# A change to a kernel

A Trainium2 kernel in raw Bass. Each change is traced through the code before it is run; then its result is given, and at the end why.

## The inputs

From the reference program:

~~~python
kernel_name = 'mk_audio_tower_d1_tok_audfeat256_r4_011a84'
~~~

The reference program's inputs, by name, type and shape:

~~~text
x: float32 [8, 375, 64]
L0_tok_l_in_w: float32 [192, 64]
L0_tok_l_in_b: float32 [192]
L0_tok_l_out_w: float32 [64, 64]
L0_tok_l_out_b: float32 [64]
L0_tok_ln1_g: float32 [64]
L0_tok_ln1_b: float32 [64]
L0_tok_ff_w1: float32 [256, 64]
L0_tok_ff_b1: float32 [256]
L0_tok_ff_w2: float32 [64, 256]
L0_tok_ff_b2: float32 [64]
L0_tok_ln2_g: float32 [64]
L0_tok_ln2_b: float32 [64]
L0_tok_m_in_w: float32 [192, 64]
L0_tok_m_in_b: float32 [192]
L0_tok_m_out_w: float32 [64, 64]
L0_tok_m_out_b: float32 [64]
L0_attn_W_Q: float32 [64, 64]
L0_attn_W_K: float32 [64, 64]
L0_attn_W_V: float32 [64, 64]
L0_ffn_Wq_pk: float32 [64, 512]
L0_ffn_pk_keys: float32 [2, 64, 8, 32]
L0_ffn_Wq: float32 [64, 512]
L0_ffn_keys_table: float32 [32768, 64]
L0_ffn_values_table: float32 [32768, 64]
L0_ffn_Wo: float32 [512, 64]
~~~

## The kernel

This version passes the check below. Parts that the changes do not touch are left out, as marked.

~~~python
from contextlib import ExitStack
import concourse.bass as bass
from concourse import mybir
import numpy as np
ALU = mybir.AluOpType
ACT = mybir.ActivationFunctionType
AX = mybir.AxisListType
F32 = mybir.dt.float32
F16 = mybir.dt.float16
BF16 = mybir.dt.bfloat16
B, L, D = 8, 375, 64
NPAIR = B // 2
KSIZE = 32
LOUT = L - KSIZE + 1
NF = L // 2 + 1
S = NF + 1
XCH = 3
XROWS = L // XCH
H = 8
DH = D // H
QT = ((0, 95), (95, 94))
EPS = 1e-5
TT = ((0, 128), (128, 128), (256, 88))
NT = len(TT)
DFF = 4 * D
NKEY = 64
TOPK = 16
DKEY = 32
NCH = NKEY * NKEY // 128
NCAND = 100
NEG = -3.0e38
FAR = -30000.0
DELTA = 5e-7
CONST = {}
# ... lines 35 to 39 left out
NCONST = _at
WT = {}
# ... lines 42 to 46 left out
NWT = _at
BIAS = {n: i for i, n in enumerate(("bq1", "bk1", "bv1", "bo1", "g1", "b1", "fb1a", "fb1b", "fb2", "g2", "b2",
                                    "bq2", "bk2", "bv2", "bo2"))}
NBIAS = len(BIAS)
def audio_tower(nc, consts, xrows, xcols, weights, biases, pkw, wq, wo, tables, out):
    with ExitStack() as ctx:
        def sb(name, shape, dt=F32):
            return ctx.enter_context(nc.sbuf_tensor(name, shape, dt))
        ps = ctx.enter_context(nc.psum_tensor("ps", [128, 8, 512], F32))
# ... lines 56 to 61 left out
        def const(name):
            return cst[:, CONST[name][0]:CONST[name][1]]
        def weight(name):
            return wts[:, WT[name][0]:WT[name][1]]
        def bias(name):
            return bia[:, BIAS[name]:BIAS[name] + 1]
# ... lines 68 to 70 left out
def token_mixer(nc, ps, hT, const, weight, bias, epst, cst, wts, bia, consts, xrows, xcols, weights, biases):
    with ExitStack() as ctx:
        def sb(name, shape, dt=F32):
            return ctx.enter_context(nc.sbuf_tensor(name, shape, dt))
        def sem(name):
            return ctx.enter_context(nc.semaphore(name))
# ... lines 77 to 81 left out
        qT = sb("qT", [128, NPAIR, S])
# ... lines 83 to 88 left out
        P = sb("P", [95, 2, 4, S])
        Z = sb("Z", [95, 2, 4])
        rz = sb("rz", [95, 2, 4])
        PT = sb("PT", [95, 2, 2, 4 * 95])
# ... lines 93 to 116 left out
        exp_done, ptr_done, pt_ready, rz_ready = sem("exp_done"), sem("ptr_done"), sem("pt_ready"), sem("rz_ready")
# ... lines 118 to 128 left out
        ahead = (score_done, on_ready, oT_ready, pt_ready, ptr_done, rz_ready, exp_done, ot_mm)
        two = [slice(0, 2), slice(2, 4)]
        def bank2(b, width=S):
            return ps[:, b, 0:2 * width].rearrange("p (a s) -> p a s", a=2)
        with nc.Block() as block:
            @block.sync
            def _(sp_):
                for count in ahead:
                    sp_.sem_inc(count, 1)
                sp_.dma_start(xr[:, :, :].rearrange("p c n -> p (c n)"), xrows.rearrange("p c b d -> p (c b d)")).then_inc(s_x, 16)
                sp_.dma_start(cst[:, :], consts).then_inc(s_const, 16)
                sp_.dma_start(xT[:, :, :], xcols).then_inc(s_x, 16)
            @block.gpsimd
            def _(pool):
                pool.wait_ge(s_x, 32)
                nc.gpsimd.tensor_copy(src[:, :, 0:1], xT[:, :, L - 1:L]).then_inc(last_done, 1)
                pool.wait_ge(k_ready, 2)
                with pool.Fori(0, NPAIR) as p:
                    pool.wait_ge(score_done, 8 * p + 1)
                    nc.gpsimd.tensor_copy(kp[:, :], kT[:, bass.ds(p, 1), :].rearrange("p a s -> p (a s)")).then_inc(kp_ready, 1)
# ... lines 149 to 338 left out
            def _(dve):
                V = nc.vector
# ... lines 341 to 369 left out
                    def normalise(t):
                        qt, b2, hf = t // 4, (t // 2) % 2, t % 2
                        n = QT[qt][1]
                        dve.wait_ge(pv_done, 8 * p + t + 1)
                        if t % 4 == 0:
                            dve.wait_ge(ot_mm, 2 * p + t // 4 + 1)
                        V.tensor_tensor(On[0:n, 64 * b2 + 32 * hf:64 * b2 + 32 * hf + 32].rearrange("p (h d) -> p h d", h=4),
                                        ps[0:n, 6 + hf, 0:32].rearrange("p (h d) -> p h d", h=4),
                                        rz[0:n, hf, :, None].to_broadcast([n, 4, DH]), ALU.mult).then_inc(on_ready, 1)
# ... lines 379 to 475 left out
def retention(nc, ps, hT, x2T, epst, const, weight):
    with ExitStack() as ctx:
        def sb(name, shape, dt=F32):
            return ctx.enter_context(nc.sbuf_tensor(name, shape, dt))
        def sem(name):
            return ctx.enter_context(nc.semaphore(name))
# ... lines 482 to 495 left out
        def flat(a):
            return a.rearrange("p a s -> p (a s)")
        with nc.Block() as block:
# ... lines 499 to 555 left out
            def _(act):
                def deviations(k):
                    for p in range(NPAIR):
                        act.wait_ge(cen_done, NPAIR * k + p + 1)
                        nc.scalar.activation(sqr[:, p, :], cen[:, p, :], ACT.Square).then_inc(sqr_done, 1)
                    for p in range(NPAIR):
                        act.wait_ge(var_mm, NPAIR * k + p + 1)
                        nc.scalar.activation(rstd[:, p, :], ps[:, 4 + p, 0:LOUT], ACT.Sqrt, bias=epst[:, :]).then_inc(std_done, 1)
                deviations(0)
                for w in range(2):
                    for p in range(NPAIR):
                        act.wait_ge(raw_mm, NPAIR * w + p + 1)
                        nc.scalar.activation(raw[:, w, p, :], ps[:, 4 * w + p, 0:LOUT], ACT.Copy).then_inc(raw_ready, 1)
                for t, (t0, n) in enumerate(TT):
                    act.wait_ge(v_mm, t + 1)
                    nc.scalar.activation(rv[0:n, t, :], ps[0:n, t, :], ACT.Copy).then_inc(v_ready, 1)
                deviations(1)
            @block.gpsimd
            def _(pool):
                for w in range(2):
                    for p in range(NPAIR):
                        pool.wait_ge(raw_ready, NPAIR * w + p + 1)
                        if w == 1:
                            pool.wait_ge(rot_ready, p + 1)
                        nc.gpsimd.tensor_tensor(rcos[:, p, :], raw[:, w, p, :], const("cos"), ALU.mult).then_inc(cos_done, 1)
            @block.vector
            def _(dve):
                V = nc.vector
                def layer_norm(k):
                    for p in range(NPAIR):
                        dve.wait_ge(mean_mm, NPAIR * k + p + 1)
                        V.tensor_tensor(cen[:, p, :], hT[:, p, :], ps[:, p, 0:LOUT], ALU.subtract).then_inc(cen_done, 1)
                    for p in range(NPAIR):
                        dve.wait_ge(std_done, NPAIR * k + p + 1)
                        V.reciprocal(rstd[:, p, :], rstd[:, p, :]).then_inc(rstd_done, 1)
                        dve.wait_ge(rstd_done, NPAIR * k + p + 1)
                        V.tensor_tensor(x2T[:, p, :], cen[:, p, :], rstd[:, p, :], ALU.mult).then_inc(ln_done, 1)
                layer_norm(0)
                for w in range(2):
                    for p in range(NPAIR):
                        dve.wait_ge(rot_mm, NPAIR * w + p + 1)
                        dve.wait_ge(cos_done, NPAIR * w + p + 1)
                        V.tensor_tensor(raw[:, w, p, :], ps[:, 4 * w + p, 0:LOUT], const("sin"), ALU.mult).then_inc(sin_done, 1)
                        dve.wait_ge(sin_done, NPAIR * w + p + 1)
                        V.tensor_tensor(rqk[:, w, p, :], raw[:, w, p, :], rcos[:, p, :], ALU.add).then_inc(rot_ready, 1)
                def decay(b):
                    for t, (t0, n) in enumerate(TT):
                        dve.wait_ge(score_mm, NT * b + t + 1)
                        if b >= 2:
                            dve.wait_ge(ret_mm, b - 1)
                        V.tensor_tensor(dec[0:n, b % 2, t, 0:LOUT - t0], ps[0:n, 3 * (b % 2) + t, 0:LOUT - t0],
                                        const("decay")[0:n, 0:LOUT - t0], ALU.mult).then_inc(dec_ready, 1)
                def add(b):
                    rows = slice(64 * (b % 2), 64 * (b % 2) + 64)
                    dve.wait_ge(ret_mm, b + 1)
                    V.tensor_tensor(hT[rows, b // 2, :], hT[rows, b // 2, :], ps[rows, 6 + b % 2, 0:LOUT], ALU.add).then_inc(ret_done, 1)
                for b in range(B):
                    decay(b)
                    if b >= 1:
                        add(b - 1)
                add(B - 1)
                layer_norm(1)
def product_key_attention(nc, ps, hT, x2T, const, pkw, wq, wo, tables, out):
    with ExitStack() as ctx:
        def sb(name, shape, dt=F32):
            return ctx.enter_context(nc.sbuf_tensor("k_" + name, shape, dt))
        def sem(name):
            return ctx.enter_context(nc.semaphore("k_" + name))
        NDC = NCH // 2
        WINDOW = (0, 2, 3, 1)
        MID0, MID1 = 6, 7
        tab = sb("tab", [128, 2, NCH, 128])
        wqh = sb("wqh", [64, 2, D])
# ... lines 629 to 636 left out
        xs = sb("xs", [64, 2, LOUT])
# ... lines 638 to 648 left out
        aS = sb("aS", [128, NT, 2, 2, 32])
        spl = sb("spl", [128, NT, 5, 2, 32], F16)
        X = sb("X", [128, 2, 4, LOUT], F16)
        E = sb("E", [128, 2, 2, LOUT])
        W = sb("W", [128, 4, 2, LOUT])
        kvs = sb("kvs", [128, LOUT])
        kv = sb("kv", [128, NT, 128])
        kT = sb("kT", [64, LOUT])
        qT = sb("qT", [64, 2, LOUT])
        P = sb("P", [128, NT, LOUT])
        nmax = sb("nmax", [128, NT])
        zz = sb("zz", [128, NT])
        rz = sb("rz", [128, NT])
        PT = sb("PT", [128, NT, LOUT])
# ... lines 663 to 667 left out
        xs_ready, sim_mm, sim_ready, top_step, thr_ready, ecs_ready, z_done, rz_z, gain_ready = (
            sem("xs_ready"), sem("sim_mm"), sem("sim_ready"), sem("top_step"), sem("thr_ready"), sem("ecs_ready"),
            sem("z_done"), sem("rz_z"), sem("gain_ready"))
        a_step, low_step, high_ready, low_ready, x_mm, x_ready = (
            sem("a_step"), sem("low_step"), sem("high_ready"), sem("low_ready"), sem("x_mm"), sem("x_ready"))
        log_mm, e_done, w_done, main_done = sem("log_mm"), sem("e_done"), sem("w_done"), sem("main_done")
        kvs_ready, kvt_mm, kv_ready, kt_mm, kT_ready, q_mm, qT_ready = (
            sem("kvs_ready"), sem("kvt_mm"), sem("kv_ready"), sem("kt_mm"), sem("kT_ready"), sem("q_mm"), sem("qT_ready"))
        s_mm, nmax_done, p_done, rz_ready, pn_ready, pt_mm, pt_ready, pt1_ready = (
            sem("s_mm"), sem("nmax_done"), sem("p_done"), sem("prz_ready"), sem("pn_ready"), sem("ppt_mm"),
            sem("ppt_ready"), sem("pt1_ready"))
        o_mm, oT_ready, y_mm, y_done = sem("o_mm"), sem("poT_ready"), sem("y_mm"), sem("y_done")
        AHEAD = {q_mm: 1, gain_ready: 1, main_done: 4, kvs_ready: 1, y_done: 1}
        def ahead(s):
            return AHEAD[s]
        def wait_alone(eng, s, value):
            eng.wait_ge(s, value)
            eng.sem_inc(passed, 1)
        def rounds(eng, body):
            with eng.Fori(0, H // 2) as hh:
                for slot in range(2):
                    body.head(hh, slot)
                    with eng.Fori(0, NPAIR) as pair:
                        for par in range(2):
                            g = hh * 8 + pair + 4 * slot
                            i = hh * 16 + pair * 2 + (8 * slot + par)
                            body.item(i, slot, par, g, pair)
        with nc.Block() as block:
            @block.sync
            def _(sync):
                def load(slot, head):
                    if isinstance(head, int):
                        t, q = tables[head], wq[:, head, :]
                        sync.dma_start(tab[:, slot, :, :], t).then_inc(s_tab[slot], 16)
                        sync.dma_start(wqh[:, slot, :], q).then_inc(s_tab[slot], 16)
                    else:
                        sync.dma_start(tab[:, slot, :, :], tables[bass.ds(head, 1)].rearrange("a p c d -> p (a c) d")).then_inc(s_tab[slot], 16)
                        sync.dma_start(wqh[:, slot, :], wq[:, bass.ds(head, 1), :].rearrange("p a d -> p (a d)")).then_inc(s_tab[slot], 16)
                for s, n in AHEAD.items():
                    sync.sem_inc(s, n)
                sync.dma_start(pkw_sb[:, :, :].rearrange("p a b -> p (a b)"), pkw).then_inc(s_load, 16)
                sync.dma_start(wos[:, :, :], wo).then_inc(s_load, 16)
                load(0, 0)
                load(1, 1)
                with sync.Fori(0, H // 2 - 1) as hh:
                    for slot in range(2):
                        wait_alone(sync, main_done, hh * (16 * NDC) + (8 * NDC * (slot + 1) + ahead(main_done)))
                        wait_alone(sync, q_mm, hh * 16 + (8 * (slot + 1) + ahead(q_mm)))
                        load(slot, hh * 2 + (slot + 2))
            @block.tensor
            def _(pe):
                mm_, tr_ = nc.tensor.matmul, nc.tensor.transpose
                eye = const("eye")
                def similarities(n, par, head):
                    pe.wait_ge(xs_ready, n + 1)
                    for t, (t0, m) in enumerate(TT):
                        rhs = (wf[:, head, :, :] if isinstance(head, int) else wf[:, bass.ds(head, 1), :, :].rearrange("p a b k -> p (a b) k"))
                        mm = mm_(ps[0:m, MID0, 128 * t:128 * t + 128], xs[:, par, t0:t0 + m], rhs, start=True, stop=True)
                    mm.then_inc(sim_mm, 1)
                def turn_scores(n, r):
                    if r == 0:
                        pe.wait_ge(low_ready, n + 1)
                    else:
                        pe.wait_ge(x_ready, 2 * n + 1)
                    bank = ps[:, MID0, :].bitcast(F16)
                    for k in range(2):
                        for t, (t0, m) in enumerate(TT):
                            mm = tr_(bank[:, LOUT * k + t0:LOUT * k + t0 + m],
                                     spl[0:m, t, 2 * r + k:2 * r + k + 2, :, :].rearrange("p b x j -> p (b x j)"), eye16[0:m, 0:m])
                    mm.then_inc(x_mm, 1)
                def log_weights(i, par, d):
                    for k in range(2):
                        c = 2 * d + k
                        mm = mm_(ps[:, 2 * (d % 2) + k, 0:LOUT], sel[:, (c // 8) % 2, c % 8, :], X[:, par, c // 8, :], start=True, stop=True)
                    mm.then_inc(log_mm, 1)
                def table_sum(i, slot, par, d):
                    for k in range(2):
                        c = 2 * d + k
                        mm = mm_(ps[:, 4 + par, 0:LOUT], tab[:, slot, 8 * WINDOW[c // 8] + c % 8, :], W[:, d % 4, k, :], start=(c == 0), stop=(c == NCH - 1))
                    mm.then_inc(main_done, 1)
                def turn_kv(i):
                    pe.wait_ge(y_done, i + ahead(y_done))
                    pe.wait_ge(kvs_ready, i + (1 + ahead(kvs_ready)))
                    for t, (t0, m) in enumerate(TT):
                        mm = tr_(ps[0:m, MID1, 128 * t:128 * t + 128], kvs[:, t0:t0 + m], eye)
                    mm.then_inc(kvt_mm, 1)
                def turn_keys(i):
                    wait_alone(pe, kv_ready, i + 1)
                    for t, (t0, m) in enumerate(TT):
                        mm = tr_(ps[0:64, MID1, t0:t0 + m], kv[0:m, t, 0:64], eye[0:m, 0:m])
                    mm.then_inc(kt_mm, 1)
                def queries(i, slot, par):
                    wait_alone(pe, kT_ready, i + 1)
                    mm_(ps[0:64, MID1, 0:LOUT], wqh[:, slot, :], xs[:, par, :], start=True, stop=True).then_inc(q_mm, 1)
                def attention_scores(i, pj, last=False):
                    if last:
                        wait_alone(pe, kT_ready, i + 1)
                    else:
                        pe.wait_ge(sim_ready, i + 2)
                        pe.wait_ge(qT_ready, i + 1)
                    for t, (t0, m) in enumerate(TT):
                        keys = t0 + m
                        bank, c0 = ((MID0, 0), (MID0, 128), (MID1, 0))[t]
                        mm_(ps[0:m, bank, c0:c0 + keys], qT[:, pj, t0:t0 + m], kT[:, 0:keys], start=True, stop=False)
                        mm = mm_(ps[0:m, bank, c0 + t0:c0 + keys], eyeb[0:m, 0:m], causb[0:m, 0:m], start=False, stop=True)
                    mm.then_inc(s_mm, 1)
                def turn_probabilities(i):
                    pe.wait_ge(pn_ready, i + 1)
                    for kt, (k0, kn) in enumerate(TT):
                        bank, c0 = ((MID1, 0), (MID0, 0), (MID1, LOUT))[kt]
                        for t, (t0, m) in enumerate(TT):
                            if t >= kt:
                                mm = tr_(ps[0:kn, bank, c0 + t0 - k0:c0 + t0 - k0 + m], P[0:m, t, k0:k0 + kn], eye[0:m, 0:m])
                    mm.then_inc(pt_mm, 1)
                def attention_output(i):
                    pe.wait_ge(pt_ready, i + 1)
                    pe.wait_ge(pt1_ready, i + 1)
                    for kt, (k0, kn) in enumerate(TT):
                        mm = mm_(ps[0:64, MID1, k0:LOUT], kv[0:kn, kt, 64:128], PT[0:kn, kt, 0:LOUT - k0], start=(kt == 0), stop=(kt == NT - 1))
                    mm.then_inc(o_mm, 1)
                def project(i, head):
                    wait_alone(pe, oT_ready, i + 1)
                    rhs = wos[:, head, :] if isinstance(head, int) else wos[:, bass.ds(head, 1), :].rearrange("p a d -> p (a d)")
                    for t, (t0, m) in enumerate(TT):
                        mm = mm_(ps[0:m, MID1, 64 * t:64 * t + 64], oT[:, t0:t0 + m], rhs, start=True, stop=True)
                    mm.then_inc(y_mm, 1)
# ... lines 794 to 806 left out
                turn_scores(0, 0)
                turn_scores(0, 1)
                pe.wait_ge(y_ready0, NT)
                pe.wait_ge(x_ready, 2)
                log_weights(0, 0, 0)
                log_weights(0, 0, 1)
                class Body:
                    @staticmethod
                    def head(hh, slot):
                        wait_alone(pe, s_tab[slot], hh * 32 + 32)
                    @staticmethod
                    def item(i, slot, par, g, pair):
                        nj = 1 - par
                        pe.wait_ge(kvs_ready, i + ahead(kvs_ready))
                        for d in range(NDC):
                            pe.wait_ge(w_done, i * NDC + (d + 1))
                            if d + 2 < NDC:
                                log_weights(i, par, d + 2)
                            else:
                                if d == NDC - 2:
                                    pe.wait_ge(x_ready, i * 2 + 3)
                                log_weights(i + 1, nj, d + 2 - NDC)
                            table_sum(i, slot, par, d)
                            if d == 0:
                                pe.wait_ge(x_ready, i * 2 + 2)
                                similarities(i + 1, nj, (g + par) // 4 if par else g // 4)
                            if d == 1:
                                turn_kv(i)
                            if d == 3:
                                turn_keys(i)
                            if d == 4:
                                queries(i, slot, par)
                            if d == 6:
                                attention_scores(i, nj)
                            if d == 9:
                                turn_probabilities(i)
                            if d == 11:
                                attention_output(i)
                                turn_scores(i + 1, 0)
                            if d == 13:
                                turn_scores(i + 1, 1)
                                project(i, g // 4 if par else ((g + 31) // 4) % 8)
                rounds(pe, Body)
                n = H * B
                turn_kv(n)
                turn_keys(n)
                attention_scores(n, 1, last=True)
                turn_probabilities(n)
                attention_output(n)
                project(n, H - 1)
            @block.scalar
            def _(act):
                A = nc.scalar.activation
                def copy_similarities(n):
                    act.wait_ge(sim_mm, n + 1)
                    A(sS[:, 0:2, :, :], ps[:, MID0, 0:256], ACT.Copy)
                    A(sS[0:88, 2, :, :], ps[0:88, MID0, 256:384], ACT.Copy).then_inc(sim_ready, 1)
                def candidate_weights(n):
                    act.wait_ge(thr_ready, n * 6 + 6)
                    A(ecs[:, :, :], rc[:, :, :], ACT.Exp)
                    A(small[:, 4, :], small[:, 3, :], ACT.Exp).then_inc(ecs_ready, 1)
                def high_part(n):
                    act.wait_ge(a_step, n * 3 + 3)
                    A(spl[:, :, 0:4, 0, :], aS[:, :, :, :, :].rearrange("p t u a j -> p t (u a) j"), ACT.Copy).then_inc(high_ready, 1)
                def copy_turned(n, par, r):
                    act.wait_ge(x_mm, n * 2 + (r + 1))
                    A(X[:, par, 2 * r:2 * r + 2, :], ps[:, MID0, :].bitcast(F16)[:, 0:2 * LOUT], ACT.Copy).then_inc(x_ready, 1)
                def exponentials(i, d):
                    act.wait_ge(log_mm, i * NDC + (d + 1))
                    A(E[:, d % 2, :, :], ps[:, 2 * (d % 2):2 * (d % 2) + 2, 0:LOUT], ACT.Exp).then_inc(e_done, 1)
                def take_sums(i, pj):
                    act.wait_ge(main_done, i * NDC + ahead(main_done))
                    A(kvs[:, :], ps[:, 4 + pj, 0:LOUT], ACT.Copy).then_inc(kvs_ready, 1)
                def scale_kv(i, pj):
                    act.wait_ge(gain_ready, i + ahead(gain_ready))
                    act.wait_ge(kvt_mm, i + 1)
                    for t, (t0, m) in enumerate(TT):
                        a = A(kv[0:m, t, :], ps[0:m, MID1, 128 * t:128 * t + 128], ACT.Copy, scale=gain[0:m, pj, t:t + 1])
                    a.then_inc(kv_ready, 1)
                def copy_keys(i):
                    act.wait_ge(kt_mm, i + 1)
                    A(kT[:, :], ps[0:64, MID1, 0:LOUT], ACT.Copy).then_inc(kT_ready, 1)
                def copy_queries(i, par):
                    act.wait_ge(q_mm, i + (1 + ahead(q_mm)))
                    A(qT[:, par, :], ps[0:64, MID1, 0:LOUT], ACT.Copy, scale=D ** -0.5).then_inc(qT_ready, 1)
                def probabilities(i):
                    act.wait_ge(nmax_done, i * 3 + 3)
                    for t, (t0, m) in enumerate(TT):
                        bank, c0 = ((MID0, 0), (MID0, 128), (MID1, 0))[t]
                        a = A(P[0:m, t, 0:t0 + m], ps[0:m, bank, c0:c0 + t0 + m], ACT.Exp, bias=nmax[0:m, t:t + 1],
                              accum_out=zz[0:m, t:t + 1])
                    a.then_inc(p_done, 1)
                def copy_turned_probabilities(i):
                    act.wait_ge(pt_mm, i + 1)
                    A(PT[:, 0, :], ps[:, MID1, 0:LOUT], ACT.Copy)
                    A(PT[0:88, 2, 0:88], ps[0:88, MID1, LOUT:LOUT + 88], ACT.Copy).then_inc(pt_ready, 1)
                def copy_output(i):
                    act.wait_ge(o_mm, i + 1)
                    A(oT[:, :], ps[0:64, MID1, 0:LOUT], ACT.Copy).then_inc(oT_ready, 1)
# ... lines 906 to 908 left out
                for t, (t0, m) in enumerate(TT):
                    act.wait_ge(y_mm0, t + 1)
                    A(y[0:m, :, t, :], ps[0:m, 2 + t, :].rearrange("p (b d) -> p b d", b=B), ACT.Copy).then_inc(y_ready0, 1)
                act.wait_ge(zeroed, 6)
                copy_similarities(0)
                candidate_weights(0)
                high_part(0)
                copy_turned(0, 0, 0)
                copy_turned(0, 0, 1)
                class Body:
                    @staticmethod
                    def head(hh, slot):
                        pass
                    @staticmethod
                    def item(i, slot, par, g, pair):
                        nj = 1 - par
                        for d in range(NDC):
                            exponentials(i, d)
                            if d == 0:
                                take_sums(i, nj)
                            if d == 1:
                                copy_similarities(i + 1)
                            if d == 2:
                                scale_kv(i, nj)
                            if d == 4:
                                copy_keys(i)
                            if d == 5:
                                copy_queries(i, par)
                            if d == 8:
                                candidate_weights(i + 1)
                                probabilities(i)
                            if d == 9:
                                high_part(i + 1)
                            if d == 10:
                                copy_turned_probabilities(i)
                            if d == 12:
                                copy_output(i)
                                copy_turned(i + 1, nj, 0)
                            if d == 14:
                                copy_turned(i + 1, nj, 1)
                rounds(act, Body)
                n = H * B
                take_sums(n, 1)
                scale_kv(n, 1)
                copy_keys(n)
                probabilities(n)
                copy_turned_probabilities(n)
                copy_output(n)
                act.wait_ge(y_done, n + 1 + ahead(y_done))
                for t, (t0, m) in enumerate(TT):
                    act.dma_start(out[:, t0:t0 + m, :].rearrange("b t d -> t b d"), y[0:m, :, t, :]).then_inc(s_out, 16)
                act.wait_ge(s_out, 16 * NT)
            @block.gpsimd
            def _(pool):
                G = nc.gpsimd
                def centre_scores(n):
                    pool.wait_ge(thr_ready, n * 6 + 6)
                    for a in range(2):
                        G.tensor_tensor(aS[:, :, :, a, :], sS[:, :, a, :].rearrange("p t (u j) -> p t u j", u=2),
                                        off[:, :, a, None, None].to_broadcast([128, NT, 2, 32]), ALU.subtract).then_inc(a_step, 1)
                    wait_alone(pool, a_step, n * 3 + 2)
                    G.tensor_scalar(aS[:, :, :, :, :], aS[:, :, :, :, :], -NEG, FAR, ALU.min, ALU.max).then_inc(a_step, 1)
                    pool.wait_ge(high_ready, n + 1)
                    G.tensor_tensor(spl[:, :, 0:4, 1, :], aS[:, :, :, :, :].rearrange("p t u a j -> p t (u a) j"),
                                    spl[:, :, 0:4, 0, :], ALU.subtract).then_inc(low_step, 1)
                    wait_alone(pool, low_step, n + 1)
                    G.tensor_copy(spl[:, :, 4, :, :], spl[:, :, 0, :, :]).then_inc(low_ready, 1)
                def normalise(i):
                    wait_alone(pool, rz_ready, i + 1)
                    for t, (t0, m) in enumerate(TT):
                        a = G.tensor_scalar(P[0:m, t, 0:t0 + m], P[0:m, t, 0:t0 + m], rz[0:m, t:t + 1], None, ALU.mult)
                    a.then_inc(pn_ready, 1)
                pool.wait_ge(zeroed, 6)
                centre_scores(0)
                class Body:
                    @staticmethod
                    def head(hh, slot):
                        pass
                    @staticmethod
                    def item(i, slot, par, g, pair):
                        normalise(i)
                        centre_scores(i + 1)
                rounds(pool, Body)
                normalise(H * B)
            @block.vector
            def _(dve):
                V = nc.vector
                MX, AM, LOW, DT, EDT = 0, 1, 2, 3, 4
                def take_tokens(par, pair):
                    s = x2T[64 * par:64 * par + 64, pair, :] if isinstance(pair, int) else \
                        x2T[64 * par:64 * par + 64, bass.ds(pair, 1), :].rearrange("p a s -> p (a s)")
                    V.tensor_copy(xs[:, par, :], s).then_inc(xs_ready, 1)
                STEPS = 6 + 6 + 6 + 2 + 3 + 3 + 3
# ... lines 1002 to 1026 left out
                def sums_drop(n):
                    wait_alone(dve, top_step, n * STEPS + 23)
                    for t in range(NT):
                        V.match_replace(rc[:, t, :], fin[:, t, 0:8], cand[:, t, :], NEG).then_inc(top_step, 1)
                def threshold(n):
                    dve.wait_ge(top_step, n * STEPS + STEPS)
                    mx = fin[:, :, 0]
                    V.tensor_reduce(small[:, AM, :], top[:, :, :, :].rearrange("p t a k -> p t (a k)"), AX.X, ALU.max,
                                    apply_absolute_value=True).then_inc(thr_ready, 1)
                    V.tensor_tensor(rc[:, :, :], cand[:, :, :], fin[:, :, 0:1].to_broadcast([128, NT, NCAND]), ALU.subtract).then_inc(thr_ready, 1)
                    dve.wait_ge(thr_ready, n * 6 + 1)
                    V.scalar_tensor_tensor(small[:, LOW, :], small[:, AM, :], -DELTA, fin[:, :, 15], ALU.mult, ALU.add).then_inc(thr_ready, 1)
                    dve.wait_ge(thr_ready, n * 6 + 3)
                    V.scalar_tensor_tensor(small[:, MX, :], mx, -80.0, small[:, LOW, :], ALU.add, ALU.max).then_inc(thr_ready, 1)
                    dve.wait_ge(thr_ready, n * 6 + 4)
                    V.tensor_tensor(small[:, DT, :], small[:, MX, :], mx, ALU.subtract)
                    V.tensor_copy(off[:, :, 1], top[:, :, 1, 0]).then_inc(thr_ready, 1)
                    V.tensor_tensor(off[:, :, 0], small[:, MX, :], top[:, :, 1, 0], ALU.subtract).then_inc(thr_ready, 1)
                def softmax_sum(n):
                    dve.wait_ge(ecs_ready, n + 1)
                    for t in range(NT):
                        V.scalar_tensor_tensor(ecs[:, t, :], cand[:, t, :], small[:, MX, t:t + 1], ecs[:, t, :], ALU.is_ge, ALU.mult,
                                               accum_out=zs[:, t:t + 1]).then_inc(z_done, 1)
                def token_gain(n, par):
                    dve.wait_ge(z_done, n * 3 + 3)
                    V.reciprocal(zs[:, :], zs[:, :]).then_inc(rz_z, 1)
                    dve.wait_ge(rz_z, n + 1)
                    V.tensor_tensor(gain[:, par, :], small[:, EDT, :], zs[:, :], ALU.mult).then_inc(gain_ready, 1)
                def weights(i, d):
                    dve.wait_ge(main_done, i * NDC + (d - 3 + ahead(main_done)))
                    dve.wait_ge(e_done, i * NDC + (d + 1))
                    V.scalar_tensor_tensor(W[:, d % 4, :, :], ps[:, 2 * (d % 2):2 * (d % 2) + 2, 0:LOUT], 0.0, E[:, d % 2, :, :],
                                           ALU.is_ge, ALU.mult).then_inc(w_done, 1)
                def row_max(i):
                    dve.wait_ge(s_mm, i + 1)
                    for t, (t0, m) in enumerate(TT):
                        bank, c0 = ((MID0, 0), (MID0, 128), (MID1, 0))[t]
                        V.tensor_reduce(nmax[0:m, t:t + 1], ps[0:m, bank, c0:c0 + t0 + m], AX.X, ALU.max, negate=True).then_inc(nmax_done, 1)
                def row_sum(i):
                    dve.wait_ge(p_done, i + 1)
                    V.reciprocal(rz[:, :], zz[:, :]).then_inc(rz_ready, 1)
                def copy_turned_probabilities(i):
                    dve.wait_ge(pt_mm, i + 1)
                    V.tensor_copy(PT[:, 1, 0:216], ps[:, MID0, 0:216]).then_inc(pt1_ready, 1)
                def add_output(i, b):
                    dve.wait_ge(y_mm, i + 1)
                    if isinstance(b, int):
                        full, part = y[:, b, 0:2, :], y[0:88, b, 2, :]
                    else:
                        full = y[:, bass.ds(b, 1), 0:2, :].rearrange("p a t d -> p (a t) d")
                        part = y[0:88, bass.ds(b, 1), 2, :].rearrange("p a d -> p (a d)")
                    V.tensor_tensor(full, full, ps[:, MID1, 0:128].rearrange("p (t d) -> p t d", t=2), ALU.add)
                    V.tensor_tensor(part, part, ps[0:88, MID1, 128:192], ALU.add).then_inc(y_done, 1)
                def cast(o, name):
                    V.tensor_copy(o, const(name)).then_inc(cast_done, 1)
                cast(sel[:, :, :, :].rearrange("p w c m -> p (w c m)"), "sel")
# ... lines 1083 to 1105 left out
                class Body:
                    @staticmethod
                    def head(hh, slot):
                        pass
                    @staticmethod
                    def item(i, slot, par, g, pair):
                        nj = 1 - par
                        for d in range(NDC):
                            weights(i, d)
                            if d == 2:
                                halves_max(i + 1, False)
                            if d == 3:
                                halves_drop(i + 1)
                            if d == 4:
                                halves_max(i + 1, True)
                            if d == 5:
                                candidates(i + 1)
                                sums_max(i + 1, False)
                            if d == 6:
                                sums_drop(i + 1)
                                sums_max(i + 1, True)
                            if d == 7:
                                threshold(i + 1)
                            if d == 8:
                                row_max(i)
                            if d == 9:
                                row_sum(i)
                            if d == 10:
                                copy_turned_probabilities(i)
                            if d == 11:
                                softmax_sum(i + 1)
                            if d == 12:
                                token_gain(i + 1, nj)
                                dve.wait_ge(q_mm, i + 1 + ahead(q_mm))
                                take_tokens(par, (pair + 1) % 4)
                            if d == 14:
                                add_output(i, pair * 2 if par else ((pair + 3) % 4) * 2 + 1)
                rounds(dve, Body)
                n = H * B
                row_max(n)
                row_sum(n)
                copy_turned_probabilities(n)
                add_output(n, B - 1)
def _constants():
    c = np.zeros((128, NCONST), np.float32)
    def put(name, a):
        lo, hi = CONST[name]
        a = np.asarray(a, np.float64 if a.dtype == np.float64 else np.float32)
        c[:a.shape[0], lo:hi] = a.reshape(a.shape[0], -1)
# ... lines 1155 to 1173 left out
    put("cos", np.tile(np.cos(angles), (2, 1)))
    put("sin", np.tile(np.sin(angles), (2, 1)))
# ... lines 1176 to 1187 left out
def _pair(w):
    z = np.zeros((128, 128), w.dtype)
    z[:64, :64] = w
    z[64:, 64:] = w
    return z
def _twice(w):
    return np.concatenate([w, w], 0)
# ... lines 1195 to 1226 left out
def kernel(**inputs):
# ... lines 1228 to 1231 left out
    for name, a in _arrays(inputs).items():
        arrays[f"in_{name}"] = a
        args[name] = nc.dram_tensor(f"in_{name}", a.shape, mybir.dt.from_np(a.dtype), kind="ExternalInput").ap()
    args["out"] = nc.dram_tensor("out_0", (B, LOUT, D), F32, kind="ExternalOutput").ap()
# ... lines 1236 to 1239 left out
~~~

## The check

Each version is built for the chip and then run in the instruction-level simulator with its race detector on. The run must end, and the outputs must be finite and agree with the reference within bounds. A version can fail by a data race, a semaphore race, a deadlock, NaN or inf, wrong values, a read of memory that it has not written, or a refusal by the build. The simulator fills memory that was never written with NaN and refuses most reads of bytes that still belong to an earlier tile. The race detector takes semaphore waits and drains, with what follows from them, as order. Queue order serves between TensorE's matmuls and transposes, except in the row-tile case below; on another engine it does not order a compute instruction's write after an earlier compute instruction's read, whatever the distance. It also counts as data races, when nothing orders them, two engines on one PSUM bank and 32-partition quadrant, reads included; two matmuls from different row tiles of one tiling mode into one bank and quadrant; and two Pool instructions in which different Q7 cores both read or both write the same 16 partitions, the cores being counted from each operand's start partition. A wait on an engine's compute instruction covers its earlier compute instructions. Most reads of SBUF or PSUM bytes last written under another tensor's name are refused, padding included.

## Change 1, to the kernel above

~~~diff
--- before.py
+++ after.py
@@ -649,7 +649,6 @@
         aS = sb("aS", [128, NT, 2, 2, 32])
         spl = sb("spl", [128, NT, 5, 2, 32], F16)
         X = sb("X", [128, 2, 4, LOUT], F16)
-        E = sb("E", [128, 2, 2, LOUT])
         W = sb("W", [128, 4, 2, LOUT])
         kvs = sb("kvs", [128, LOUT])
         kv = sb("kv", [128, NT, 128])
@@ -683,6 +682,8 @@
         def wait_alone(eng, s, value):
             eng.wait_ge(s, value)
             eng.sem_inc(passed, 1)
+        def score_area(t, pj):
+            return ((4 + pj, 0), (4 + pj, 128), (MID1, 0))[t]
         def rounds(eng, body):
             with eng.Fori(0, H // 2) as hh:
                 for slot in range(2):
@@ -719,7 +720,7 @@
                 mm_, tr_ = nc.tensor.matmul, nc.tensor.transpose
                 eye = const("eye")
                 def similarities(n, par, head):
-                    pe.wait_ge(xs_ready, n + 1)
+                    wait_alone(pe, xs_ready, n + 1)
                     for t, (t0, m) in enumerate(TT):
                         rhs = (wf[:, head, :, :] if isinstance(head, int) else wf[:, bass.ds(head, 1), :, :].rearrange("p a b k -> p (a b) k"))
                         mm = mm_(ps[0:m, MID0, 128 * t:128 * t + 128], xs[:, par, t0:t0 + m], rhs, start=True, stop=True)
@@ -756,25 +757,22 @@
                     for t, (t0, m) in enumerate(TT):
                         mm = tr_(ps[0:64, MID1, t0:t0 + m], kv[0:m, t, 0:64], eye[0:m, 0:m])
                     mm.then_inc(kt_mm, 1)
-                def queries(i, slot, par):
+                def queries(i, slot, par, pj):
+                    mm_(ps[0:64, 4 + pj, 0:LOUT], wqh[:, slot, :], xs[:, par, :], start=True, stop=True).then_inc(q_mm, 1)
+                def attention_scores(i, pj, last=False):
+                    if not last:
+                        pe.wait_ge(qT_ready, i + 1)
                     wait_alone(pe, kT_ready, i + 1)
-                    mm_(ps[0:64, MID1, 0:LOUT], wqh[:, slot, :], xs[:, par, :], start=True, stop=True).then_inc(q_mm, 1)
-                def attention_scores(i, pj, last=False):
-                    if last:
-                        wait_alone(pe, kT_ready, i + 1)
-                    else:
-                        pe.wait_ge(sim_ready, i + 2)
-                        pe.wait_ge(qT_ready, i + 1)
                     for t, (t0, m) in enumerate(TT):
                         keys = t0 + m
-                        bank, c0 = ((MID0, 0), (MID0, 128), (MID1, 0))[t]
+                        bank, c0 = score_area(t, pj)
                         mm_(ps[0:m, bank, c0:c0 + keys], qT[:, pj, t0:t0 + m], kT[:, 0:keys], start=True, stop=False)
                         mm = mm_(ps[0:m, bank, c0 + t0:c0 + keys], eyeb[0:m, 0:m], causb[0:m, 0:m], start=False, stop=True)
                     mm.then_inc(s_mm, 1)
-                def turn_probabilities(i):
-                    pe.wait_ge(pn_ready, i + 1)
+                def turn_probabilities(i, pj):
+                    pe.wait_ge(p_done, i + 1)
                     for kt, (k0, kn) in enumerate(TT):
-                        bank, c0 = ((MID1, 0), (MID0, 0), (MID1, LOUT))[kt]
+                        bank, c0 = ((MID1, 0), (4 + pj, 0), (MID1, LOUT))[kt]
                         for t, (t0, m) in enumerate(TT):
                             if t >= kt:
                                 mm = tr_(ps[0:kn, bank, c0 + t0 - k0:c0 + t0 - k0 + m], P[0:m, t, k0:k0 + kn], eye[0:m, 0:m])
@@ -807,9 +805,12 @@
                 turn_scores(0, 0)
                 turn_scores(0, 1)
                 pe.wait_ge(y_ready0, NT)
-                pe.wait_ge(x_ready, 2)
                 log_weights(0, 0, 0)
                 log_weights(0, 0, 1)
+                pe.wait_ge(e_done, 1)
+                log_weights(0, 0, 2)
+                pe.wait_ge(x_ready, 2)
+                similarities(1, 1, 0)
                 class Body:
                     @staticmethod
                     def head(hh, slot):
@@ -817,41 +818,41 @@
                     @staticmethod
                     def item(i, slot, par, g, pair):
                         nj = 1 - par
-                        pe.wait_ge(kvs_ready, i + ahead(kvs_ready))
                         for d in range(NDC):
+                            pe.wait_ge(e_done, i * NDC + (d + 2))
+                            if d + 3 < NDC:
+                                log_weights(i, par, d + 3)
+                            else:
+                                if d == NDC - 3:
+                                    pe.wait_ge(x_ready, i * 2 + 3)
+                                log_weights(i + 1, nj, d + 3 - NDC)
                             pe.wait_ge(w_done, i * NDC + (d + 1))
-                            if d + 2 < NDC:
-                                log_weights(i, par, d + 2)
-                            else:
-                                if d == NDC - 2:
-                                    pe.wait_ge(x_ready, i * 2 + 3)
-                                log_weights(i + 1, nj, d + 2 - NDC)
                             table_sum(i, slot, par, d)
-                            if d == 0:
-                                pe.wait_ge(x_ready, i * 2 + 2)
-                                similarities(i + 1, nj, (g + par) // 4 if par else g // 4)
                             if d == 1:
                                 turn_kv(i)
+                            if d == 2:
+                                queries(i, slot, par, nj)
                             if d == 3:
                                 turn_keys(i)
-                            if d == 4:
-                                queries(i, slot, par)
-                            if d == 6:
+                            if d == 5:
                                 attention_scores(i, nj)
-                            if d == 9:
-                                turn_probabilities(i)
-                            if d == 11:
+                            if d == 8:
+                                turn_probabilities(i, nj)
+                            if d == 10:
                                 attention_output(i)
                                 turn_scores(i + 1, 0)
-                            if d == 13:
+                            if d == 12:
                                 turn_scores(i + 1, 1)
                                 project(i, g // 4 if par else ((g + 31) // 4) % 8)
+                            if d == 14:
+                                pe.wait_ge(x_ready, i * 2 + 4)
+                                similarities(i + 2, par, (g + 1) // 4)
                 rounds(pe, Body)
                 n = H * B
                 turn_kv(n)
                 turn_keys(n)
                 attention_scores(n, 1, last=True)
-                turn_probabilities(n)
+                turn_probabilities(n, 1)
                 attention_output(n)
                 project(n, H - 1)
             @block.scalar
@@ -872,8 +873,9 @@
                     act.wait_ge(x_mm, n * 2 + (r + 1))
                     A(X[:, par, 2 * r:2 * r + 2, :], ps[:, MID0, :].bitcast(F16)[:, 0:2 * LOUT], ACT.Copy).then_inc(x_ready, 1)
                 def exponentials(i, d):
+                    act.wait_ge(main_done, i * NDC + (d - 3 + ahead(main_done)))
                     act.wait_ge(log_mm, i * NDC + (d + 1))
-                    A(E[:, d % 2, :, :], ps[:, 2 * (d % 2):2 * (d % 2) + 2, 0:LOUT], ACT.Exp).then_inc(e_done, 1)
+                    A(W[:, d % 4, :, :], ps[:, 2 * (d % 2):2 * (d % 2) + 2, 0:LOUT], ACT.Exp).then_inc(e_done, 1)
                 def take_sums(i, pj):
                     act.wait_ge(main_done, i * NDC + ahead(main_done))
                     A(kvs[:, :], ps[:, 4 + pj, 0:LOUT], ACT.Copy).then_inc(kvs_ready, 1)
@@ -886,13 +888,13 @@
                 def copy_keys(i):
                     act.wait_ge(kt_mm, i + 1)
                     A(kT[:, :], ps[0:64, MID1, 0:LOUT], ACT.Copy).then_inc(kT_ready, 1)
-                def copy_queries(i, par):
+                def copy_queries(i, par, pj):
                     act.wait_ge(q_mm, i + (1 + ahead(q_mm)))
-                    A(qT[:, par, :], ps[0:64, MID1, 0:LOUT], ACT.Copy, scale=D ** -0.5).then_inc(qT_ready, 1)
-                def probabilities(i):
+                    A(qT[:, par, :], ps[0:64, 4 + pj, 0:LOUT], ACT.Copy, scale=D ** -0.5).then_inc(qT_ready, 1)
+                def probabilities(i, pj):
                     act.wait_ge(nmax_done, i * 3 + 3)
                     for t, (t0, m) in enumerate(TT):
-                        bank, c0 = ((MID0, 0), (MID0, 128), (MID1, 0))[t]
+                        bank, c0 = score_area(t, pj)
                         a = A(P[0:m, t, 0:t0 + m], ps[0:m, bank, c0:c0 + t0 + m], ACT.Exp, bias=nmax[0:m, t:t + 1],
                               accum_out=zz[0:m, t:t + 1])
                     a.then_inc(p_done, 1)
@@ -914,7 +916,6 @@
                 candidate_weights(0)
                 high_part(0)
                 copy_turned(0, 0, 0)
-                copy_turned(0, 0, 1)
                 class Body:
                     @staticmethod
                     def head(hh, slot):
@@ -925,33 +926,33 @@
                         for d in range(NDC):
                             exponentials(i, d)
                             if d == 0:
+                                copy_turned(i, par, 1)
+                            if d == 2:
+                                copy_similarities(i + 1)
+                            if d == 3:
                                 take_sums(i, nj)
-                            if d == 1:
-                                copy_similarities(i + 1)
-                            if d == 2:
+                            if d == 5:
                                 scale_kv(i, nj)
-                            if d == 4:
+                            if d == 6:
+                                copy_queries(i, par, nj)
+                            if d == 7:
                                 copy_keys(i)
-                            if d == 5:
-                                copy_queries(i, par)
-                            if d == 8:
+                            if d == 10:
+                                probabilities(i, nj)
                                 candidate_weights(i + 1)
-                                probabilities(i)
-                            if d == 9:
+                            if d == 11:
                                 high_part(i + 1)
-                            if d == 10:
+                            if d == 12:
                                 copy_turned_probabilities(i)
-                            if d == 12:
+                            if d == 14:
                                 copy_output(i)
                                 copy_turned(i + 1, nj, 0)
-                            if d == 14:
-                                copy_turned(i + 1, nj, 1)
                 rounds(act, Body)
                 n = H * B
                 take_sums(n, 1)
                 scale_kv(n, 1)
                 copy_keys(n)
-                probabilities(n)
+                probabilities(n, 1)
                 copy_turned_probabilities(n)
                 copy_output(n)
                 act.wait_ge(y_done, n + 1 + ahead(y_done))
@@ -973,11 +974,6 @@
                                     spl[:, :, 0:4, 0, :], ALU.subtract).then_inc(low_step, 1)
                     wait_alone(pool, low_step, n + 1)
                     G.tensor_copy(spl[:, :, 4, :, :], spl[:, :, 0, :, :]).then_inc(low_ready, 1)
-                def normalise(i):
-                    wait_alone(pool, rz_ready, i + 1)
-                    for t, (t0, m) in enumerate(TT):
-                        a = G.tensor_scalar(P[0:m, t, 0:t0 + m], P[0:m, t, 0:t0 + m], rz[0:m, t:t + 1], None, ALU.mult)
-                    a.then_inc(pn_ready, 1)
                 pool.wait_ge(zeroed, 6)
                 centre_scores(0)
                 class Body:
@@ -986,10 +982,8 @@
                         pass
                     @staticmethod
                     def item(i, slot, par, g, pair):
-                        normalise(i)
                         centre_scores(i + 1)
                 rounds(pool, Body)
-                normalise(H * B)
             @block.vector
             def _(dve):
                 V = nc.vector
@@ -1053,30 +1047,26 @@
                     dve.wait_ge(rz_z, n + 1)
                     V.tensor_tensor(gain[:, par, :], small[:, EDT, :], zs[:, :], ALU.mult).then_inc(gain_ready, 1)
                 def weights(i, d):
-                    dve.wait_ge(main_done, i * NDC + (d - 3 + ahead(main_done)))
                     dve.wait_ge(e_done, i * NDC + (d + 1))
-                    V.scalar_tensor_tensor(W[:, d % 4, :, :], ps[:, 2 * (d % 2):2 * (d % 2) + 2, 0:LOUT], 0.0, E[:, d % 2, :, :],
+                    V.scalar_tensor_tensor(W[:, d % 4, :, :], W[:, d % 4, :, :], 1.0, W[:, d % 4, :, :],
                                            ALU.is_ge, ALU.mult).then_inc(w_done, 1)
-                def row_max(i):
+                def row_max(i, pj):
                     dve.wait_ge(s_mm, i + 1)
                     for t, (t0, m) in enumerate(TT):
-                        bank, c0 = ((MID0, 0), (MID0, 128), (MID1, 0))[t]
+                        bank, c0 = score_area(t, pj)
                         V.tensor_reduce(nmax[0:m, t:t + 1], ps[0:m, bank, c0:c0 + t0 + m], AX.X, ALU.max, negate=True).then_inc(nmax_done, 1)
                 def row_sum(i):
                     dve.wait_ge(p_done, i + 1)
                     V.reciprocal(rz[:, :], zz[:, :]).then_inc(rz_ready, 1)
-                def copy_turned_probabilities(i):
+                def copy_turned_probabilities(i, pj):
                     dve.wait_ge(pt_mm, i + 1)
-                    V.tensor_copy(PT[:, 1, 0:216], ps[:, MID0, 0:216]).then_inc(pt1_ready, 1)
+                    V.tensor_copy(PT[:, 1, 0:216], ps[:, 4 + pj, 0:216]).then_inc(pt1_ready, 1)
                 def add_output(i, b):
                     dve.wait_ge(y_mm, i + 1)
-                    if isinstance(b, int):
-                        full, part = y[:, b, 0:2, :], y[0:88, b, 2, :]
-                    else:
-                        full = y[:, bass.ds(b, 1), 0:2, :].rearrange("p a t d -> p (a t) d")
-                        part = y[0:88, bass.ds(b, 1), 2, :].rearrange("p a d -> p (a d)")
-                    V.tensor_tensor(full, full, ps[:, MID1, 0:128].rearrange("p (t d) -> p t d", t=2), ALU.add)
-                    V.tensor_tensor(part, part, ps[0:88, MID1, 128:192], ALU.add).then_inc(y_done, 1)
+                    for t, (t0, m) in enumerate(TT):
+                        o = y[0:m, b, t, :] if isinstance(b, int) else y[0:m, bass.ds(b, 1), t, :].rearrange("p a d -> p (a d)")
+                        a = V.scalar_tensor_tensor(o, ps[0:m, MID1, 64 * t:64 * t + 64], rz[0:m, t:t + 1], o, ALU.mult, ALU.add)
+                    a.then_inc(y_done, 1)
                 def cast(o, name):
                     V.tensor_copy(o, const(name)).then_inc(cast_done, 1)
                 cast(sel[:, :, :, :].rearrange("p w c m -> p (w c m)"), "sel")
@@ -1127,24 +1117,25 @@
                             if d == 7:
                                 threshold(i + 1)
                             if d == 8:
-                                row_max(i)
+                                row_max(i, nj)
                             if d == 9:
-                                row_sum(i)
-                            if d == 10:
-                                copy_turned_probabilities(i)
-                            if d == 11:
-                                softmax_sum(i + 1)
-                            if d == 12:
-                                token_gain(i + 1, nj)
                                 dve.wait_ge(q_mm, i + 1 + ahead(q_mm))
                                 take_tokens(par, (pair + 1) % 4)
-                            if d == 14:
+                            if d == 10:
+                                row_sum(i)
+                            if d == 11:
+                                copy_turned_probabilities(i, nj)
+                            if d == 12:
+                                softmax_sum(i + 1)
+                            if d == 13:
+                                token_gain(i + 1, nj)
+                            if d == 15:
                                 add_output(i, pair * 2 if par else ((pair + 3) % 4) * 2 + 1)
                 rounds(dve, Body)
                 n = H * B
-                row_max(n)
+                row_max(n, 1)
                 row_sum(n)
-                copy_turned_probabilities(n)
+                copy_turned_probabilities(n, 1)
                 add_output(n, B - 1)
 def _constants():
     c = np.zeros((128, NCONST), np.float32)
~~~

### Trace

1. The diff, in order.
 - Buffers: `E` is dropped; `score_area` puts scores in bank `4 + pj` and in MID1.
 - PE bodies: `similarities` uses `wait_alone`; `queries` targets bank `4 + pj`; `attention_scores` drops `sim_ready`; `turn_probabilities` waits on `p_done` instead of `pn_ready`.
 - PE prologue: the `x_ready` wait moves; `log_weights(0, 0, 2)` and `similarities(1, 1, 0)` are added.
 - PE item: waits on `e_done`, logs run 3 ahead, the `kvs_ready` wait is gone, `similarities(i + 2)` runs at d 14 behind `x_ready >= i*2 + 4`.
 - ACT: exponentials write `W` after `main_done`; the prologue loses `copy_turned(0, 0, 1)`; each item does `copy_turned(i, par, 1)` at d 0; other stages move later.
 - Pool: `normalise` is gone.
 - DVE: `weights` works in place on `W`; `add_output` scales by `rz`; stages move.

2. `W` slots. `exponentials(i, d)` waits for `main_done` at `i*16 + d + 1` (ahead is 4). The previous reader of slot `d % 4` is `table_sum(i, d-4)`, which brings the count to `4 + 16i + d - 3`, the same number. For d = 0 that is `table_sum(i-1, 12)`. The DVE waits on `e_done` before its in-place access, and PE waits on `w_done`. Testing E >= 1 stands for testing the logarithm >= 0. This closes.

3. Log banks 0 to 3. `log_weights(d+3)` writes bank pair `(d+1) % 2`, last read by `exponentials(d+1)`; PE waits for `e_done >= 16i + d + 2`, exactly that instruction. In the prologue, log 2 follows `e_done >= 1`. Is `X[:, 0, 0:2]` written before log 0, now that `x_ready >= 2` is later? `turn_scores(0, 1)` already waits for `x_ready >= 1`. The DVE no longer reads these banks. Closed.

4. Bank `4 + pj`. `take_sums(i)` reads it; `turn_kv(i)` waits for `kvs_ready >= i + 2`, which is that copy, before `queries(i)` writes at d 2. Scores overwrite the queries after `qT_ready`. Turned probabilities overwrite scores after `p_done`, which follows `nmax_done` and so the row maxima too. `attention_output(i)` waits for `pt1_ready`, so the DVE copy is over before `table_sum(i+1, 0)` starts accumulating there. The dropped item-start `kvs_ready` wait was already implied by the previous `turn_kv`. For MID1, score tile 2 follows `kT_ready`, and the later reuse follows `p_done`, `pt_ready`, `oT_ready` and `y_done`. No conflict here.

5. `rz` is written at d 10 and read by `add_output` at d 15, with nothing waiting on `rz_ready`. Is the read ordered on the DVE? `project(i)` at PE d 12 follows `w_done` for `weights(i, 12)`, a DVE instruction after `row_sum(i)`; `add_output` waits for `y_mm`. A wait on an engine's compute instruction covers its earlier compute instructions, so the reciprocal is covered. In the tail, `pt1_ready` is waited on by `attention_output(n)` and gives the same path. The operands (one PSUM tensor, one SBUF tensor, one SBUF scalar) respect the one-PSUM-tensor limit that the Trainium skill's PSUM page states for VectorE.

6. `xs` and heads. `take_tokens` in item i waits for the queries of item i; before the change, `similarities(1)` needed `xs_ready >= 2` while the DVE loop made one per item, which places two in the prologue. So `similarities(i+2)`, needing `i + 3`, is met by item i. Head index `(g + 1)//4` reaches 8 at g = 31, as the old `(g + par)//4` did at par 1; the size of `wf` is in a left-out line, but index 8 was reached already.

7. Stage order in a middle item, i = 20.
 - PE d 1 `turn_kv` needs ACT's `take_sums` after exponential 3; log 3 was issued at d 0, and `main_done >= 324` is `table_sum(19, 15)`.
 - PE d 3 needs `scale_kv` after exponential 5; log 5 is issued at d 2.
 - PE d 5 needs `copy_keys` after exponential 7; log 7 is issued at d 4.
 - PE d 8 needs `probabilities` after exponential 10; log 10 is issued at d 7.
 - PE d 10 needs `copy_turned_probabilities` after exponential 12; log 12 is issued at d 9.
 - PE d 12 needs `copy_output` and the r = 0 turned copy after exponential 14; log 14 is issued at d 11.
 No cycle in the middle of the run.

8. Counting `x_ready`. The increments come from `copy_turned`: one in the prologue, `copy_turned(0, 0, 0)`; then two in each item, at d 0 (item i, r = 1) and d 14 (item i+1, r = 0). After item 0 the count is 3; after `copy_turned(1, ·, 1)` at d 0 of item 1 it is 4. PE at item 0, d 14 runs `pe.wait_ge(x_ready, i * 2 + 4)`, that is 4. So PE in item 0 waits for ACT in item 1. Can ACT get there? `exponentials(1, 0)` needs log (1, 0), issued by PE at d 13, and `main_done >= 17`, met by `table_sum(0, 12)`; the turned scores came at d 12. It can. At item 20 the need is 44, met at d 0 of item 21.

9. The last item. `i = hh*16 + pair*2 + (8*slot + par)` has the maximum 48 + 6 + 9 = 63. PE at d 14 waits for `x_ready >= 130`. ACT supplies 1 + 64*2 = 129 in all, the last being `copy_turned(64, ·, 0)` at d 14 of item 63. There is no item 64 on ACT: after `rounds(act, Body)` comes `take_sums(n, 1)`. `AHEAD` gives `x_ready` nothing. Before the change the prologue did both copies, so the total was 130; now the r = 1 copy for number 64 has no place.

10. Could ACT's tail release PE? `take_sums(64, 1)` waits for `main_done >= 64*16 + 4 = 1028`. PE, halted after `table_sum(63, 14)`, has brought it to 4 + 63*16 + 15 = 1027. ACT needs `table_sum(63, 15)`, which stands after PE's wait. Neither moves.

11. A second wait of the same kind follows: at d 15 PE runs `pe.wait_ge(e_done, i * NDC + (d + 2))`, 63*16 + 17 = 1025. ACT executes 64*16 = 1024 exponentials. This too could never be met.

12. Remaining places. Dropping the Pool normalisation leaves `pn_ready` unused, with no waiter left. `sS` is rewritten at ACT d 2, after `high_part(i)` waited for the Pool step and `candidate_weights(i)` for the DVE. `spl` is rewritten after `copy_turned(i, par, 1)` has waited for `x_mm`. `P` is rewritten after `s_mm` of the next item, behind PE's earlier reads. No earlier fault appears.

13. Weighing: the buffer reuse in steps 2 to 5 is ordered, and items 0 to 62 run. In item 63 the tensor queue waits for `x_ready` 130 against a supply of 129, and the scalar queue waits for `main_done` 1028 against 1027. This is certain on every schedule, so the forecast is a hang near the end of the run.

Verdict before the run: it deadlocks (chance of passing: 3 in 100).

### Result

The version deadlocked.

~~~text
DeadlockException: Deadlock detected!
simulate(): machine quiescent with 14 timeline(s) still parked — deadlock:
  The program has branches, so an instruction said to be still to come may never run.
  Core 0: PE is stuck at I-2585 (RegisterAlu, just before kernel.py:726): k_x_ready (Sem204) is 129 and must be >= 130. Everything found on this core that adds to it has run; ACT I-3222 (Activation, kernel.py:874) is the last in program order.
  Core 0: PL is stuck at I-4336 (EventSemaphore): barri
~~~

## Trying a fix

Steps 9 to 11 found this fault. PE's line in the message, `k_x_ready` at 129 and `must be >= 130`, is item 63, d 14; the cut PL line adds nothing. A repair must supply ACT's `copy_turned(64, ., 1)` and, for d 15, exponential 1025.

~~~diff
--- before.py
+++ after.py
@@ -950,4 +950,6 @@
                 rounds(act, Body)
                 n = H * B
+                exponentials(n, 0)
+                copy_turned(n, 0, 1)
                 take_sums(n, 1)
                 scale_kv(n, 1)
~~~

The new exponential needs `main_done` 1025 from `table_sum(63, 12)` and `log_mm` 1025 from PE d 13; the copy needs `x_mm` 130 from d 12. PE then gets `x_ready` 130 and `e_done` 1025, and `table_sum(63, 15)` gives `take_sums` its 1028. `W` slot 0 is free by then. The surplus `similarities(65)` needs `xs_ready` 66, likely met by two in the prologue plus 64. A race that the deadlock hid remains the risk. Chance of passing: 85 in 100.

The patched version passed the check.

The pass confirms that both counts now suffice and that no later race or wrong value shows; the patched version was not run on a chip. It cures the fault, giving up no overlap inside the loop. "A repair must supply" is too strong: a peeled last item on PE, without `similarities(65)` and the logs of item 64, would avoid both waits. Neither added call was tested alone. The `xs_ready` count guessed at left-out lines.

## Why change 1 failed

A wait above the total of all increments never ends; the rule comes from the code and the deadlock message. Before the change PE's largest `x_ready` wait was `i * 2 + 3`, below the supply with both prologue copies, and only the DVE waited on `e_done`, never past the last exponential in the loop. A chip would hang too, since the count is fixed by the program.

The trace in hindsight. Step 9 decided it, and step 10 explains why ACT's tail could not release PE; the printed part of the message does not show ACT's wait. Step 11 named a second unmet wait, on `e_done`. The failing version never reached it, and the patched version meets it through `exponentials(n, 0)`. Step 6 inferred two `xs_ready` increments in left-out prologue lines; the pass shows that the supply is enough. The failing run supports the earlier steps as far as reaching the last item without another report, and the patched version's pass covers the later accesses in the simulator.

To carry over. When a pipelined loop's stages move across the item boundary, count each semaphore's whole supply against the last trip's waits. Where the missing next item would have supplied a count, the tail can run that stage, or the last trip can leave out the wait and the work behind it.
